# A change to a kernel

A Trainium2 kernel in raw Bass. Each change is traced through the code before it is run; then its result is given, and at the end why.

## The inputs

The reference program's inputs, by name, type and shape:

~~~text
x: float32 [2, 256, 64, 64]
L0_conv_gn_gamma: float32 [256]
L0_conv_gn_beta: float32 [256]
L0_conv_w_qkv: float32 [768, 256]
L0_conv_w_proj: float32 [256, 256]
L0_conv_b_proj: float32 [256]
L1_conv_W: float32 [256, 4]
L1_conv_b: float32 [256]
L2_conv_w1: float32 [64, 256]
L2_conv_bn1_g: float32 [64]
L2_conv_bn1_b: float32 [64]
L2_conv_bn1_m: float32 [64]
L2_conv_bn1_v: float32 [64]
L2_conv_woff: float32 [27, 64, 3, 3]
L2_conv_boff: float32 [27]
L2_conv_w2: float32 [64, 64, 3, 3]
L2_conv_dcn_b: float32 [64]
L2_conv_bn2_g: float32 [64]
L2_conv_bn2_b: float32 [64]
L2_conv_bn2_m: float32 [64]
L2_conv_bn2_v: float32 [64]
L2_conv_w3: float32 [256, 64]
L2_conv_bn3_g: float32 [256]
L2_conv_bn3_b: float32 [256]
L2_conv_bn3_m: float32 [256]
L2_conv_bn3_v: float32 [256]
L3_conv_gn1_g: float32 [256]
L3_conv_gn1_b: float32 [256]
L3_conv_dw1: float32 [256, 1, 7, 7]
L3_conv_pw1: float32 [18, 256, 1, 1]
L3_conv_pwb1: float32 [18]
L3_conv_w1: float32 [256, 256, 3, 3]
L3_conv_b1: float32 [256]
L3_conv_gn2_g: float32 [256]
L3_conv_gn2_b: float32 [256]
L3_conv_dw2: float32 [256, 1, 7, 7]
L3_conv_pw2: float32 [18, 256, 1, 1]
L3_conv_pwb2: float32 [18]
L3_conv_w2: float32 [256, 256, 3, 3]
L3_conv_b2: float32 [256]
~~~

## The kernel

This version passes the check below. Parts that the changes do not touch are left out, as marked.

~~~python
from contextlib import ExitStack
import numpy as np
import concourse.bass as bass
from concourse import mybir
F32, F16, I32 = mybir.dt.float32, mybir.dt.float16, mybir.dt.int32
ALU = mybir.AluOpType
ACT = mybir.ActivationFunctionType
AX = mybir.AxisListType
B, C, H, W = 2, 256, 64, 64
PIX = H * W
CH = C // 128
NT = PIX // 128
# ... lines 13 to 15 left out
CHUNK = 512
NCH = PIX // CHUNK
TY = H + 2
KK = 9
# ... lines 20 to 29 left out
GN0_G, GN0_B, BN3_G, BN3_B, BN3_M, BN3_V, GN1_G, GN1_B, B1, GN2_G, GN2_B, B2 = range(12)
BN1_G, BN1_B, BN1_M, BN1_V, DCN_B, BN2_G, BN2_B, BN2_M, BN2_V = range(9)
def program(nc, x, wqkv, wproj, pos_l, pos_r, vec, vec64, w1, woff, boff, w2, w3, dw, pw, pwb, wd,
            ident, mean32, mean8, sel2, sel3, base2, base3, out):
    ctx = ExitStack()
    with ctx:
        def sb(name, shape, dt=F32):
            return ctx.enter_context(nc.sbuf_tensor(name, shape, dt))
        def sem(name):
            return ctx.enter_context(nc.semaphore(name))
        table64 = nc.dram_tensor("corners64", (TY * TY, 4 * CB), F32, kind="Internal").ap()
        table256 = nc.dram_tensor("corners256", (TY * TY, 4 * C), F32, kind="Internal").ap()
        X = sb("X", [128, CH, PIX])
# ... lines 43 to 60 left out
        bnst = sb("bnst", [128, CH, 8, 6])
# ... lines 62 to 70 left out
        bn3b = sb("bn3b", [128, CH])
# ... lines 72 to 76 left out
        class Carver:
            def __init__(self, start=0):
                self.at = start
            def f32(self, *dims, parts=128, dt=F32):
                n = int(np.prod(dims))
                words = n if dt != F16 else n // 2
                view = arena[0:parts, self.at:self.at + words]
# ... lines 84 to 107 left out
        POSL = [att.f32(2, C, parts=38) for _ in range(2)]
        bot = Carver()
        HP2 = bot.f32(PW2 * PW2, parts=CB)
        STG2 = [bot.f32(CHUNK, parts=CB) for _ in range(2)]
        TS2 = [bot.f32(4, CB) for _ in range(2)]
        T2 = [bot.f32(CHUNK, parts=3 * O2) for _ in range(2)]
# ... lines 114 to 120 left out
        IDX2 = bot.f32(NT + 5, KK, dt=I32)
        IS2 = bot.f32(4, KK, dt=I32)
# ... lines 123 to 125 left out
        H2 = [bot.f32(128, parts=CB) for _ in range(2)]
        dcn = Carver()
        OUT = dcn.f32(CH, PIX)
        hole = dcn.at
        HP7 = dcn.f32(CH, PW7 * PW7)
        after = dcn.at
# ... lines 132 to 134 left out
        T3 = [dcn.f32(CHUNK, parts=7 * O3) for _ in range(2)]
# ... lines 136 to 138 left out
        TAPS = NCH * KK
# ... lines 140 to 152 left out
        ZERO = Carver().f32(4 * C)
        ps = ctx.enter_context(nc.psum_tensor("ps", [128, 8, CHUNK], F32))
        psf = ps[:, :, :].rearrange("p a b -> p (a b)")
        loaded = sem("loaded")
        dve_step = sem("dve_step")
        act_step = sem("act_step")
        pool_step = sem("pool_step")
        zeroed = sem("zeroed")
        base_loaded = sem("base_loaded")
# ... lines 162 to 167 stand in the diff
        aol_free = sem("aol_free")
        unit_ready = sem("unit_ready")
        unit_copied = sem("unit_copied")
        key_cast = sem("key_cast")
        query_cast = sem("query_cast")
        mx_ready = sem("mx_ready")
        mx_done = sem("mx_done")
        mstat_ready = sem("mstat_ready")
        aux_ready = sem("aux_ready")
# ... lines 177 to 207 left out
        is_ready = sem("is_ready")
# ... lines 209 to 213 left out
        e_free = sem("e_free")
# ... lines 215 to 229 left out
        arrived = sem("arrived")
        go_act = sem("go_act")
        go_dve = sem("go_dve")
        go_pe = sem("go_pe")
        go_pool = sem("go_pool")
# ... lines 235 to 241 left out
        def chunk(n):
            return bass.ds(n * CHUNK, CHUNK)
# ... lines 244 to 259 left out
        for g in range(STEPS // 2):
            if rows_in(g) is not None:
                aux.append(("rows", rows_in(g)))
            if sums_in(g) is not None:
# ... lines 264 to 269 left out
        def _(sp):
            def load_x(b):
                for i in range(4):
                    at = slice(i * PIX // 4, (i + 1) * PIX // 4)
                    sp.dma_start(X[:, :, at], x[bass.ds(b, 1), :, at].rearrange("o (a p) n -> p (o a) n", p=128)).then_inc(x_part[i], 16)
# ... lines 275 to 279 left out
            for dst, src in first_loads:
                sp.dma_start(dst, src).then_inc(norm_loaded, 16)
# ... lines 282 to 287 left out
            sp.sem_inc(go_act, 1)
            sp.sem_inc(go_dve, 1)
            sp.sem_inc(go_pe, 1)
            sp.sem_inc(go_pool, 1)
            for dst, src in loads:
                sp.dma_start(dst, src).then_inc(loaded, 16)
# ... lines 294 to 306 left out
            def table_writes(p, n, stage, table, cc):
# ... lines 308 to 310 left out
                for dy in range(2):
                    for dx in range(2):
                        for r in range(2):
                            dst = rows[bass.ds(8 * n + r + 1 - dy, 4, 2), 1 - dx:1 - dx + W, 2 * dy + dx, :]
                            sp.dma_start(dst.rearrange("y x c -> x y c"),
                                             stage[r * W:(r + 1) * W, :, :]).then_inc(ts_free[p], 16)
            for b in range(B):
# ... lines 318 to 325 left out
                sp.sem_inc(go_act, 1)
                sp.sem_inc(go_dve, 1)
                sp.sem_inc(go_pe, 1)
                sp.sem_inc(go_pool, 1)
# ... lines 330 to 334 left out
                with sp.Fori(0, NCH // 2) as n2:
                    for p in range(2):
# ... lines 337 to 339 left out
                        for q in range(2):
                            sp.dma_start(POSL[p][32 * q:32 * q + 6], pos_l[:, bass.ds(2 * n, 2), :]).then_inc(aol_ready[p], 16)
# ... lines 342 to 361 left out
                sp.sem_inc(go_act, 1)
                sp.sem_inc(go_dve, 1)
                sp.sem_inc(go_pe, 1)
                sp.sem_inc(go_pool, 1)
# ... lines 366 to 369 left out
                sp.sem_inc(go_act, 1)
                sp.sem_inc(go_dve, 1)
                sp.sem_inc(go_pe, 1)
                sp.sem_inc(go_pool, 1)
                with sp.Fori(0, NCH // 2) as n2:
# ... lines 375 to 381 left out
                sp.sem_inc(go_act, 1)
                sp.sem_inc(go_dve, 1)
                sp.sem_inc(go_pe, 1)
                sp.sem_inc(go_pool, 1)
# ... lines 386 to 388 left out
                sp.sem_inc(go_act, 1)
                sp.sem_inc(go_dve, 1)
                sp.sem_inc(go_pe, 1)
                sp.sem_inc(go_pool, 1)
                with sp.Fori(0, NT) as t:
                    sp.wait_ge(weighted, 1)
                    sp.sem_inc(weighted, -1)
                    sp.sem_inc(pr_ready, 1)
                    sp.sem_inc(g2_free, 1)
                sp.sem_inc(pr_ready, 1)
                sp.drain().then_inc(arrived, 1)
                sp.wait_ge(arrived, 5)
                sp.sem_inc(arrived, -5)
                sp.sem_inc(go_act, 1)
# ... lines 403 to 415 stand in the diff
                    sp.drain().then_inc(arrived, 1)
                    sp.wait_ge(arrived, 5)
                    sp.sem_inc(arrived, -5)
                    sp.sem_inc(go_act, 1)
                    sp.sem_inc(go_dve, 1)
                    sp.sem_inc(go_pe, 1)
                    sp.sem_inc(go_pool, 1)
                    with sp.Fori(0, NCH // 2) as n2:
# ... lines 424 to 430 left out
                    sp.sem_inc(go_act, 1)
                    sp.sem_inc(go_dve, 1)
                    sp.sem_inc(go_pe, 1)
                    sp.sem_inc(go_pool, 1)
# ... lines 435 to 439 left out
                    sp.sem_inc(go_act, 1)
                    sp.sem_inc(go_dve, 1)
                    sp.sem_inc(go_pe, 1)
                    sp.sem_inc(go_pool, 1)
                    def samples_done():
                        sp.wait_ge(half_done, 1)
                        sp.sem_inc(half_done, -1)
                        sp.sem_inc(acc_free, 1)
                        sp.sem_inc(samp_ready, 1)
                        sp.sem_inc(g_free, 2)
                    def group_done(g):
                        for oh in range(CH):
# ... lines 452 to 457 stand in the diff
                    with sp.Fori(0, 2 * KK) as i:
                        samples_done()
                    with sp.Fori(1, NCH) as g:
                        with sp.Fori(0, 4) as i:
                            samples_done()
                        group_done(g - 1)
                        with sp.Fori(4, 2 * KK) as i:
                            samples_done()
                    sp.sem_inc(samp_ready, 2)
                    group_done(NCH - 1)
                    if layer == 1:
                        sp.wait_ge(fo_sent, 16 * NCH * CH)
                        sp.sem_inc(fo_sent, -16 * NCH * CH)
# ... lines 471 to 473 left out
                    sp.sem_inc(go_act, 1)
                    sp.sem_inc(go_dve, 1)
                    sp.sem_inc(go_pe, 1)
                    sp.sem_inc(go_pool, 1)
        @block.gpsimd
        def _(pool):
# ... lines 480 to 490 left out
            pool.wait_ge(go_pool, 1)
            pool.sem_inc(go_pool, -1)
# ... lines 493 to 499 left out
            for b in range(B):
# ... lines 501 to 510 left out
                pool.wait_ge(go_pool, 1)
                pool.sem_inc(go_pool, -1)
# ... lines 513 to 527 left out
                for n in range(STEPS):
# ... lines 529 to 532 left out
                    if kc == 1:
                        pool.tensor_tensor(SUMS[u % 2][:, 0, :], P[(n - 1) % 4][:, 0, :], P[n % 4][:, 0, :],
                                           ALU.add).then_inc(sum_a, 2)
                    elif kc > 1:
                        pool.wait_ge(sum_a, n)
                        pool.tensor_tensor(SUMS[u % 2][:, 0, :], SUMS[u % 2][:, 0, :], P[n % 4][:, 0, :],
                                           ALU.add).then_inc(sum_a, 1)
# ... lines 540 to 545 left out
                pool.wait_ge(go_pool, 1)
                pool.sem_inc(go_pool, -1)
# ... lines 548 to 550 left out
                pool.memset(IDX2[:, NT:NT + 5, :], 0).then_inc(pool_step, 1)
# ... lines 552 to 554 left out
                pool.wait_ge(go_pool, 1)
                pool.sem_inc(go_pool, -1)
                pool.drain().then_inc(arrived, 1)
                pool.wait_ge(go_pool, 1)
                pool.sem_inc(go_pool, -1)
                pool.drain().then_inc(arrived, 1)
                pool.wait_ge(go_pool, 1)
                pool.sem_inc(go_pool, -1)
                with pool.Fori(0, NT // 4) as t4:
                    for q in range(4):
                        p = q % 2
                        pool.wait_ge(is_ready, 1)
                        pool.sem_inc(is_ready, -1)
                        pool.wait_ge(g2_free, 1)
                        pool.sem_inc(g2_free, -1)
                        for k in range(KK):
                            pool.indirect_dma_start(G2[p][:, k, :], None, table64,
# ... lines 572 to 580 stand in the diff
                for layer in range(2):
                    pool.memset(HP7.rearrange("p a n -> p (a n)"), 0.0).then_inc(pool_step, 1)
                    pool.wait_ge(pool_step, 1)
                    pool.sem_inc(pool_step, -1)
                    pool.memset(IDX3[:, TAPS * 4:], 0).then_inc(pool_step, 1)
                    pool.wait_ge(pool_step, 1)
                    pool.sem_inc(pool_step, -1)
                    pool.memset(W4_3[:, TAPS * 16:], 0.0).then_inc(pool_step, 1)
                    pool.wait_ge(pool_step, 1)
# ... lines 590 to 592 left out
                    pool.wait_ge(go_pool, 1)
                    pool.sem_inc(go_pool, -1)
                    pool.drain().then_inc(arrived, 1)
                    pool.wait_ge(go_pool, 1)
                    pool.sem_inc(go_pool, -1)
                    pool.drain().then_inc(arrived, 1)
                    pool.wait_ge(go_pool, 1)
                    pool.sem_inc(go_pool, -1)
                    with pool.Fori(0, TAPS // 3) as i:
                        for k in range(3):
                            pool.wait_ge(is_ready, 1)
                            pool.sem_inc(is_ready, -1)
                            for t in range(4):
# ... lines 606 to 608 left out
                                pool.indirect_dma_start(
                                    G3[4 * k + t].rearrange("p a c -> p (a c)"), None, table256,
                                    bass.IndirectOffsetOnAxis(ap=IS3[:, k, t:t + 1], axis=0)).then_inc(g_ready[k][t // 2], 16)
                    pool.wait_ge(is_ready, 3)
                    pool.sem_inc(is_ready, -3)
                    pool.drain().then_inc(arrived, 1)
                    pool.wait_ge(go_pool, 1)
                    pool.sem_inc(go_pool, -1)
        @block.tensor
        def _(pe):
            mm, tr = nc.tensor.matmul, nc.tensor.transpose
            pe.drain().then_inc(arrived, 1)
            pe.wait_ge(go_pe, 1)
            pe.sem_inc(go_pe, -1)
# ... lines 623 to 627 left out
            def offset_conv(table, img, halves, pw_, ksize, wts, tbuf, no, sel, written_out=False):
                ko = ksize * no
                n = 4 * pw_
                def rows(blk, p):
                    pe.wait_ge(image_ready, 1)
                    pe.sem_inc(image_ready, -1)
                    for j in range(2):
                        first = True
                        for half in range(halves):
                            for ky in range(ksize):
                                last = mm(ps[0:ko, 2 + 2 * p + j, 0:n], wts(half, ky),
                                          img(half)[:, bass.ds((8 * blk + 4 * j + ky) * pw_, n)],
# ... lines 640 to 659 left out
                if written_out:
                    for n2 in range(NCH // 2 - 2):
                        two(n2)
                else:
                    with pe.Fori(0, NCH // 2 - 2) as n2:
                        two(n2)
                for p in range(2):
                    table(NCH - 2 + p, p)
                    rows(NCH - 3 + p, 1 - p)
                    shifted(p)
                rows(NCH - 1, 1)
                shifted(0)
                shifted(1)
            for b in range(B):
                gn_means(mean32_s)
                pe.drain().then_inc(arrived, 1)
                pe.wait_ge(go_pe, 1)
                pe.sem_inc(go_pe, -1)
                def unit(i):
# ... lines 679 to 681 left out
                    if kind == "v":
                        for k in range(2):
                            t = 2 * c + k
                            for half in range(CH):
                                last = mm(ps[:, i % 4, k * C:(k + 1) * C], X[:, half, t * 128:(t + 1) * 128],
                                          wqkv_s[:, half, 2 * C:3 * C], start=(half == 0), stop=(half == CH - 1))
                    else:
                        at = "qk".index(kind) * C + pair * 128
                        for half in range(CH):
                            last = mm(ps[:, i % 4, :], wqkv_s[:, half, at:at + 128],
                                      X[:, half, c * CHUNK:(c + 1) * CHUNK], start=(half == 0), stop=(half == CH - 1))
# ... lines 693 to 758 left out
                for g in range(STEPS // 2):
# ... lines 760 to 765 left out
                    if rows_in(g) is not None:
# ... lines 767 to 770 left out
                    if sums_in(g) is not None:
# ... lines 772 to 776 left out
                for n2 in range(NCH // 2):
                    for p in range(2):
# ... lines 779 to 783 left out
                        for oh in range(CH):
                            for half in range(CH):
                                mm(ps[:, 2 * p + oh, :], wproj_s[:, half, oh * 128:(oh + 1) * 128],
                                   QF[half][:, chunk(2 * n2 + p)], start=(half == 0), stop=False)
                        for k in range(2):
                            for oh in range(CH):
                                group = slice(32 * oh, 32 * oh + 6)
                                last = mm(ps[:, 2 * p + oh, k * C:(k + 1) * C], POSL[p][group, k, oh * 128:(oh + 1) * 128],
                                          pos_r_s[group, :], start=False, stop=(k == 1), tile_position=(32 * oh, 0))
                        last.then_inc(proj_ready, 2)
                pe.drain().then_inc(arrived, 1)
                pe.wait_ge(go_pe, 1)
                pe.sem_inc(go_pe, -1)
                pe.drain().then_inc(arrived, 1)
                pe.wait_ge(go_pe, 1)
                pe.sem_inc(go_pe, -1)
                def conv1(n):
                    pe.wait_ge(h1_free, 2)
                    pe.sem_inc(h1_free, -2)
                    for half in range(CH):
                        for q in range(2):
                            last = mm(ps[q * CB:(q + 1) * CB, 0, :], w1_s[:, half, :], X[:, half, chunk(n + q)],
                                      start=(half == 0), stop=(half == CH - 1), tile_position=(0, q * CB))
                    last.then_inc(h1_ready, 2)
                def table2(n, p):
# ... lines 809 to 816 left out
                    if p == 1 and n < NCH - 1:
# ... lines 818 to 822 left out
                pe.wait_ge(go_pe, 1)
                pe.sem_inc(go_pe, -1)
                pe.drain().then_inc(arrived, 1)
                pe.wait_ge(go_pe, 1)
                pe.sem_inc(go_pe, -1)
# ... lines 828 to 837 left out
                def mixed(p):
# ... lines 839 to 847 left out
                    pe.wait_ge(e_free, 1)
                    pe.sem_inc(e_free, -1)
                    for oh in range(CH):
                        last = mm(ps[:, 3 + p, oh * 128:(oh + 1) * 128], w3_s[:, oh * 128:(oh + 1) * 128],
                                  H2[p], start=True, stop=True)
                    last.then_inc(e_ready, 1)
                summed(0)
                with pe.Fori(0, NT // 2) as t2:
                    for p in range(2):
                        summed(1 - p)
                        mixed(p)
                pe.wait_ge(smt_ready, 2)
                pe.sem_inc(smt_ready, -2)
# ... lines 861 to 869 stand in the diff
                    pe.wait_ge(go_pe, 1)
                    pe.sem_inc(go_pe, -1)
                    def table3(n, p):
                        pe.wait_ge(stage_ready, 2)
                        pe.sem_inc(stage_ready, -2)
                        pe.wait_ge(tp_free, 1)
                        pe.sem_inc(tp_free, -1)
                        for t in range(4):
                            for half in range(CH):
# ... lines 879 to 884 left out
                    pe.wait_ge(go_pe, 1)
                    pe.sem_inc(go_pe, -1)
                    pe.drain().then_inc(arrived, 1)
                    pe.wait_ge(go_pe, 1)
                    pe.sem_inc(go_pe, -1)
# ... lines 890 to 898 left out
                    def tap(k):
# ... lines 900 to 902 left out
                        for oh in range(CH):
                            for half in range(CH):
                                last = mm(ps[:, 6 + oh, :],
                                          WD[:, k, half, oh * 128:(oh + 1) * 128], ST[k % 3][:, half, :],
# ... lines 907 to 912 left out
                    with pe.Fori(0, NCH) as g:
# ... lines 914 to 919 left out
                    pe.wait_ge(go_pe, 1)
                    pe.sem_inc(go_pe, -1)
        @block.scalar
        def _(act):
            af = nc.scalar.activation
            act.drain().then_inc(arrived, 1)
            act.wait_ge(go_act, 1)
            act.sem_inc(go_act, -1)
            def normed_chunks(norm):
                norm(0, 0)
                norm(1, 1)
                with act.Fori(0, NCH // 2 - 1) as n2:
# ... lines 932 to 934 left out
            for b in range(B):
                act.wait_ge(scalar_in, 1)
                act.sem_inc(scalar_in, -1)
                af(X[:, 1, :], X[:, 1, :], ACT.Identity, scale=gsc[:, 1:2], bias=gbi[:, 1:2]).then_inc(act_step, 1)
                act.wait_ge(act_step, 1)
                act.sem_inc(act_step, -1)
                act.drain().then_inc(arrived, 1)
                act.wait_ge(go_act, 1)
                act.sem_inc(go_act, -1)
                def row_copy(i):
                    act.wait_ge(aux_ready, aux_at[("rows", i)] + 1)
                    af(MROW[i // 4 % 2][:, i % 4 * 128:(i % 4 + 1) * 128], ps[:, 7, 0:128], ACT.Copy,
                       scale=1.0 / (HALF_SCALE ** 2 * ROW_COEF)).then_inc(aux_done, 1)
                def sums_copy(u):
# ... lines 949 to 951 left out
                    af(RC, ps[:, 7, :], ACT.Copy).then_inc(aux_done, 1)
                def weights(n):
# ... lines 954 to 958 left out
                    af(P[n % 4].rearrange("p h q -> p (h q)"),
                       ps[:, 2 * (n % 2):2 * (n % 2) + 2, :].rearrange("p h q -> p (h q)"),
                       ACT.Exp, scale=float(D) ** -0.5).then_inc(p_ready, 1)
                def raw_output(u):
# ... lines 963 to 965 left out
                    af(ORAW[u % 2], ps[:, 6, :], ACT.Copy).then_inc(o_done, 1)
                def unit_copy(i):
# ... lines 968 to 973 left out
                    af(to, ps[:, i % 4, :], ACT.Copy).then_inc(unit_copied, 1)
# ... lines 975 to 981 left out
                for g in range(STEPS // 2):
                    weights(2 * g)
                    weights(2 * g + 1)
                    if rows_in(g) is not None:
                        row_copy(rows_in(g))
                    if sums_in(g) is not None:
# ... lines 988 to 993 left out
                act.wait_ge(go_act, 1)
                act.sem_inc(go_act, -1)
                act.drain().then_inc(arrived, 1)
                act.wait_ge(go_act, 1)
                act.sem_inc(go_act, -1)
                def norm2(n, p):
# ... lines 1000 to 1004 left out
                    af(STG2[p], ps[half, 0, :], ACT.Relu, scale=bnf1[half, 0:1], bias=bnf1[half, 1:2]).then_inc(stage_ready, 1)
                    af(HP2.rearrange("p (y x) -> p y x", y=PW2)[:, bass.ds(8 * n + 1, 8), 1:1 + W],
                            ps[half, 0, :].rearrange("p (y x) -> p y x", x=W), ACT.Relu,
                            scale=bnf1[half, 0:1], bias=bnf1[half, 1:2]).then_inc(act_step, 1)
                    act.wait_ge(act_step, 1)
                    act.sem_inc(act_step, -1)
# ... lines 1011 to 1015 left out
                act.wait_ge(go_act, 1)
                act.sem_inc(go_act, -1)
                af(MASK2, OFF2[:, :, O3:O2], ACT.Sigmoid).then_inc(mask_ready, 1)
                act.drain().then_inc(arrived, 1)
                act.wait_ge(go_act, 1)
                act.sem_inc(go_act, -1)
                def staged2(t, q):
                    p = q % 2
                    act.wait_ge(smt_ps, 1)
                    act.sem_inc(smt_ps, -1)
                    act.sem_inc(pr_free, 1)
                    af(SMT2[p][:, 0:4, :].rearrange("p a b -> p (a b)"), ps[:, 6 * p, :],
# ... lines 1028 to 1048 stand in the diff
                for layer in range(2):
                    src = X[:, :, :] if layer == 0 else OUT
                    act.drain().then_inc(arrived, 1)
                    act.wait_ge(go_act, 1)
                    act.sem_inc(go_act, -1)
                    def norm3(n, p):
                        act.wait_ge(stage_free, 1)
                        act.sem_inc(stage_free, -1)
                        for half in range(CH):
                            af(STG3[p][:, half, :], src[:, half, chunk(n)], ACT.Relu,
                                   scale=gsc[:, half:half + 1], bias=gbi[:, half:half + 1]).then_inc(stage_ready, 1)
                        for half in range(CH):
                            padded = HP7[:, half, :].rearrange("p (y x) -> p y x", y=PW7)
                            af(padded[:, bass.ds(8 * n + 3, 8), 3:3 + W],
                                   src[:, half, chunk(n)].rearrange("p (y x) -> p y x", x=W), ACT.Relu,
                                   scale=gsc[:, half:half + 1], bias=gbi[:, half:half + 1]).then_inc(act_step, 1)
                        act.wait_ge(act_step, 2)
                        act.sem_inc(act_step, -2)
# ... lines 1067 to 1070 left out
                    act.wait_ge(go_act, 1)
                    act.sem_inc(go_act, -1)
                    act.drain().then_inc(arrived, 1)
                    act.wait_ge(go_act, 1)
                    act.sem_inc(go_act, -1)
                    def weights(j, k):
                        af(WS3[:, k, :], W4_3[:, bass.ds(j * 16, 16)], ACT.Copy).then_inc(act_step, 1)
                    def products(i, k):
                        act.wait_ge(act_step, 1)
                        act.sem_inc(act_step, -1)
                        for h in range(2):
                            act.wait_ge(acc_free, 1)
                            act.sem_inc(acc_free, -1)
                            act.wait_ge(g_ready[k][h], (i + 1 + (2 * b + layer) * (TAPS // 3)) * 32)
                            act.sem_inc(gathers_seen, 1)
                            for t in (2 * h, 2 * h + 1):
                                af(ps[:, h, (t % 2) * C:(t % 2 + 1) * C], G3[4 * k + t][:, 0, :], ACT.Copy,
                                       scale=WS3[:, k, 4 * t:4 * t + 1]).then_inc(prod_ready, 1)
                        weights(3 * i + k + 1, (k + 1) % 3)
                        af(IS3[:, k, :], IDX3[:, bass.ds((3 * i + k + 3) * 4, 4)], ACT.Copy).then_inc(is_ready, 1)
                    def staged(k):
# ... lines 1092 to 1095 left out
                        for half in range(CH):
                            af(ST[k][:, half, :], ps[:, 2 + half, :], ACT.Copy).then_inc(st_ready, 1)
                    def output(g):
                        for oh in range(CH):
                            act.wait_ge(o_ready, 1)
                            act.sem_inc(o_ready, -1)
                            if oh == CH - 1:
                                act.sem_inc(st_free, 1)
                            af(OUT[:, oh, chunk(g)], ps[:, 6 + oh, :], ACT.Identity,
                                    bias=vec_s[:, B1, oh:oh + 1]).then_inc(evicted, 1)
                    def three(i, begins=False, evict=None):
                        for k in range(3):
                            products(i, k)
                            if k > 0 or not begins:
                                staged((k - 1) % 3)
                            if k == 1 and evict is not None and layer == 0:
                                output(evict)
                    weights(0, 0)
                    af(IS3.rearrange("p a t -> p (a t)"), IDX3[:, 0:12], ACT.Copy).then_inc(is_ready, 3)
                    three(0, begins=True)
                    with act.Fori(1, 3) as k3:
                        three(k3)
                    with act.Fori(1, NCH) as g:
                        three(3 * g, evict=g - 1)
                        with act.Fori(1, 3) as k3:
                            three(3 * g + k3)
                    staged(2)
                    if layer == 0:
                        output(NCH - 1)
                    act.wait_ge(act_step, 1)
                    act.sem_inc(act_step, -1)
# ... lines 1127 to 1129 left out
                    act.wait_ge(go_act, 1)
                    act.sem_inc(go_act, -1)
        @block.vector
        def _(dve):
# ... lines 1134 to 1142 left out
            dve.sem_inc(e_free, 2)
# ... lines 1144 to 1150 left out
            dve.wait_ge(go_dve, 1)
            dve.sem_inc(go_dve, -1)
            def fold(sc, bi, g, bb, m, var, extra=None):
                v.tensor_scalar(sc, var, EPS, None, ALU.add).then_inc(dve_step, 1)
# ... lines 1155 to 1162 left out
                if extra is None:
# ... lines 1164 to 1169 left out
                else:
# ... lines 1171 to 1173 left out
                    v.tensor_tensor(bi, bi, sc, ALU.mult).then_inc(dve_step, 1)
                    dve.wait_ge(dve_step, 1)
                    dve.sem_inc(dve_step, -1)
                    v.tensor_tensor(bi, bi, bb, ALU.add).then_inc(dve_step, 1)
                    dve.wait_ge(dve_step, 1)
                    dve.sem_inc(dve_step, -1)
            def col(i):
                return vec64_s[:, i:i + 1]
            fold(bnf[:, 0:1], bnf[:, 1:2], col(BN1_G), col(BN1_B), col(BN1_M), col(BN1_V))
# ... lines 1183 to 1198 stand in the diff
                dve.wait_ge(dve_step, 1)
                dve.sem_inc(dve_step, -1)
                v.tensor_tensor(gsq[:, :], mv[:, :, 0], mv[:, :, 0], ALU.mult).then_inc(dve_step, 1)
                dve.wait_ge(dve_step, 1)
                dve.sem_inc(dve_step, -1)
                v.tensor_tensor(mv[:, :, 1], mv[:, :, 1], gsq[:, :], ALU.add).then_inc(dve_step, 1)
                dve.wait_ge(dve_step, 1)
                dve.sem_inc(dve_step, -1)
                dve.sem_inc(gn_stat, 1)
# ... lines 1208 to 1218 left out
                v.tensor_scalar(grs[:, :], gvar[:, :], EPS, None, ALU.add).then_inc(dve_step, 1)
# ... lines 1220 to 1224 left out
                v.tensor_tensor(gsc[:, :], grs[:, :], vec_s[:, gamma, :], ALU.mult).then_inc(dve_step, 1)
# ... lines 1226 to 1230 left out
                v.tensor_tensor(gbi[:, :], vec_s[:, beta, :], gtm[:, :], ALU.subtract).then_inc(dve_step, 1)
                dve.wait_ge(dve_step, 1)
                dve.sem_inc(dve_step, -1)
            def table_and_offsets(stage, pv, off, base, ksize, pw_, tbuf, sel, no):
# ... lines 1235 to 1245 left out
                def block(blk, p):
                    for kx in range(ksize):
                        for j in range(2):
# ... lines 1249 to 1258 left out
                            else:
                                ins = v.scalar_tensor_tensor(rows, moved, sel[:, kx:kx + 1], rows,
                                                             op0=ALU.mult, op1=ALU.add)
                            ins.then_inc(chain if kx < ksize - 1 else t_ready, 1)
                    dve.sem_inc(chain, -2 * (ksize - 1))
                    at = bass.ds(blk * 4 * no, 4 * no)
                    dve.wait_ge(off_ready, 1)
                    dve.sem_inc(off_ready, -1)
                    v.tensor_tensor(off.rearrange("p a b -> p (a b)")[:, at], ps[:, 6 + p, 0:4 * no],
                                        base.rearrange("p a b -> p (a b)")[:, at], ALU.add).then_inc(off_free, 1)
                tiles(0)
                tiles(1)
                with dve.Fori(0, NCH // 2 - 1) as n2:
# ... lines 1272 to 1274 left out
                for p in range(2):
                    block(NCH - 2 + p, p)
            def corners(off, co, fr, fl, w4, idx, sorted_by, mask=None):
# ... lines 1278 to 1299 left out
                v.scalar_tensor_tensor(co[:, :, 0:KK], fl2[:, :, :, 0], float(TY), fl2[:, :, :, 1],
                                            op0=ALU.mult, op1=ALU.add).then_inc(dve_step, 1)
# ... lines 1302 to 1306 left out
                v.tensor_scalar(co, fr, -1.0, 1.0, ALU.mult, ALU.add).then_inc(dve_step, 1)
                dve.wait_ge(dve_step, 1)
                dve.sem_inc(dve_step, -1)
                if mask is not None:
# ... lines 1311 to 1317 left out
                dve.wait_ge(dve_step, 1)
                dve.sem_inc(dve_step, -1)
                v.tensor_tensor(w4(1), sorted_by(cy[:, :, :, 0]), sorted_by(fy[:, :, :, 1]), ALU.mult).then_inc(dve_step, 1)
                dve.wait_ge(dve_step, 1)
                dve.sem_inc(dve_step, -1)
                v.tensor_tensor(w4(2), sorted_by(fy[:, :, :, 0]), sorted_by(cy[:, :, :, 1]), ALU.mult).then_inc(dve_step, 1)
                dve.wait_ge(dve_step, 1)
                dve.sem_inc(dve_step, -1)
                v.tensor_tensor(w4(3), sorted_by(fy[:, :, :, 0]), sorted_by(fy[:, :, :, 1]), ALU.mult).then_inc(dve_step, 1)
# ... lines 1327 to 1333 stand in the diff
                dve.sem_inc(dve_step, -1)
                dve.drain().then_inc(arrived, 1)
                dve.wait_ge(go_dve, 1)
                dve.sem_inc(go_dve, -1)
                def cast_keys(i):
                    _, pair, c = units[i]
                    dve.wait_ge(unit_copied, i + 1)
                    v.tensor_scalar(KH[pair][:, c * CHUNK:(c + 1) * CHUNK], KF[pair][:, c * CHUNK:(c + 1) * CHUNK],
                                    HALF_SCALE, None, ALU.mult).then_inc(key_cast, 1)
                def maximum(m):
# ... lines 1344 to 1347 left out
                    v.tensor_reduce(mxp[i % 2][:, :, j], ps[:, 4:6, :], AX.X, ALU.max).then_inc(mx_done, 1)
# ... lines 1349 to 1353 left out
                    v.tensor_reduce(MSTAT.rearrange("p (h a) -> p h a", h=2)[:, :, 0], mxp[i % 2], AX.X, ALU.max,
                                    negate=True).then_inc(mstat_ready, 1)
                def add_b(n):
# ... lines 1357 to 1362 left out
                    if kc == 1:
                        v.tensor_tensor(SUMS[u % 2][:, 1, :], P[(n - 1) % 4][:, 1, :], P[n % 4][:, 1, :],
                                        ALU.add).then_inc(sum_b, 2)
                    else:
                        dve.wait_ge(sum_b, n)
                        v.tensor_tensor(SUMS[u % 2][:, 1, :], SUMS[u % 2][:, 1, :], P[n % 4][:, 1, :],
                                        ALU.add).then_inc(sum_b, 1)
# ... lines 1370 to 1395 left out
                with dve.Fori(0, NCH // 2) as n2:
                    for p in range(2):
                        for oh in range(CH):
                            at = chunk(2 * n2 + p)
                            dve.wait_ge(proj_ready, 1)
                            dve.sem_inc(proj_ready, -1)
                            if oh == CH - 1:
                                dve.sem_inc(aol_free, 1)
                            v.tensor_tensor(X[:, oh, at], ps[:, 2 * p + oh, :], X[:, oh, at], ALU.add).then_inc(proj_free, 1)
                dve.drain().then_inc(arrived, 1)
                dve.wait_ge(go_dve, 1)
                dve.sem_inc(go_dve, -1)
                dve.wait_ge(base_loaded, 16)
                dve.sem_inc(base_loaded, -16)
                v.tensor_tensor(BASE2, BASE2, boff_s[:, :].unsqueeze(1).to_broadcast([128, NT, O2]), ALU.add).then_inc(dve_step, 1)
# ... lines 1411 to 1413 left out
                dve.wait_ge(go_dve, 1)
                dve.sem_inc(go_dve, -1)
                table_and_offsets(TS2, ps[:, 1, 0:4 * CB], OFF2, BASE2, 3, PW2, T2, sel2_s, O2)
                dve.drain().then_inc(arrived, 1)
                dve.wait_ge(go_dve, 1)
                dve.sem_inc(go_dve, -1)
                corners(OFF2, CO2, FR2, FL2, lambda c: W4_2[:, :, :, c], IDX2[:, 0:NT, :], lambda ap: ap, MASK2)
                dve.drain().then_inc(arrived, 1)
                dve.wait_ge(go_dve, 1)
                dve.sem_inc(go_dve, -1)
                def weigh(t, turn, p):
                    w = ps[:, 5, p * KK * 4:(p + 1) * KK * 4]
                    v.tensor_copy(w, W4_2.rearrange("p a k c -> p (a k c)")[:, bass.ds(t * KK * 4, KK * 4)]).then_inc(dve_step, 1)
                    dve.wait_ge(dve_step, 1)
                    dve.sem_inc(dve_step, -1)
                    dve.wait_ge(pr_free, 1)
                    dve.sem_inc(pr_free, -1)
                    dve.wait_ge(g2_ready[p], (turn + 1 + b * (NT // 2)) * 16 * KK)
                    dve.sem_inc(gathers_seen, 1)
                    v.tensor_tensor(PR2[p].rearrange("p q (k c) -> p k q c", k=KK),
                                    G2[p].rearrange("p k (q c) -> p k q c", q=4),
                                    w.rearrange("p (k q) -> p k q", q=4).unsqueeze(3).to_broadcast([128, KK, 4, CB]),
                                    ALU.mult).then_inc(weighted, 1)
                def residual(t, p):
                    dve.wait_ge(e_ready, 1)
                    dve.sem_inc(e_ready, -1)
                    at = bass.ds(t * 128, 128)
                    for oh in range(CH):
# ... lines 1442 to 1468 stand in the diff
                                             pw_s[:, layer, half, :].unsqueeze(1).to_broadcast([128, 49, O3]),
                                             ALU.mult).then_inc(dve_step, 1)
                        dve.wait_ge(dve_step, 1)
                        dve.sem_inc(dve_step, -1)
                    dve.drain().then_inc(arrived, 1)
                    dve.wait_ge(go_dve, 1)
                    dve.sem_inc(go_dve, -1)
                    dve.wait_ge(wd_loaded, 32)
                    v.tensor_tensor(BASE3, BASE3, pwb_s[:, layer, :].unsqueeze(1).to_broadcast([128, NT, O3]),
                                         ALU.add).then_inc(dve_step, 1)
# ... lines 1479 to 1482 left out
                    dve.wait_ge(go_dve, 1)
                    dve.sem_inc(go_dve, -1)
                    corners(OFF3, OFF3, FR3, FL3,
                            lambda c: W4_3[:, 0:TAPS * 16].rearrange("p (g k t c) -> p c g t k", g=NCH, k=KK, t=4)[:, c],
                            IDX3[:, 0:TAPS * 4].rearrange("p (g k t) -> p g t k", g=NCH, k=KK),
                            lambda ap: ap.rearrange("p (g t) k -> p g t k", g=NCH))
                    dve.drain().then_inc(arrived, 1)
                    dve.wait_ge(go_dve, 1)
                    dve.sem_inc(go_dve, -1)
                    def output(g):
                        for oh in range(CH):
                            dve.wait_ge(o_ready, 1)
                            dve.sem_inc(o_ready, -1)
                            if oh == CH - 1:
                                dve.sem_inc(st_free, 1)
                            v.scalar_tensor_tensor(OUT[:, oh, chunk(g)], ps[:, 6 + oh, :],
                                                   vec_s[:, B2, oh:oh + 1], X[:, oh, chunk(g)],
                                                   op0=ALU.add, op1=ALU.add).then_inc(evicted, 1)
                    def sampled(k, h):
                        dve.wait_ge(prod_ready, 2)
                        dve.sem_inc(prod_ready, -2)
                        for corner in range(1, 4):
                            for t in (2 * h, 2 * h + 1):
# ... lines 1506 to 1508 left out
                                last = v.scalar_tensor_tensor(SAMP[k][:, t, :] if corner == 3 else acc,
                                                              G3[4 * k + t][:, corner, :],
                                                              WS3[:, k, 4 * t + corner:4 * t + corner + 1], acc,
                                                              op0=ALU.mult, op1=ALU.add)
                                if corner < 3:
                                    last.then_inc(chain, 1)
                        last.then_inc(half_done, 1)
                        dve.sem_inc(chain, -4)
                    def three(evict=None):
                        for k in range(3):
                            sampled(k, 0)
# ... lines 1520 to 1533 stand in the diff
def constants():
    ident = np.eye(128, dtype=np.float32)
    mean32 = np.kron(np.eye(4), np.full((32, 32), 1 / 32)).astype(np.float32)
    mean8 = np.kron(np.eye(16), np.full((8, 8), 1 / 8)).astype(np.float32)
    sel2 = np.zeros((3 * O2, 3 + O2), np.float32)
    sel3 = np.zeros((7 * O3, 7 + O3), np.float32)
    for sel, ks, no in ((sel2, 3, O2), (sel3, 7, O3)):
        for kx in range(ks):
# ... lines 1542 to 1598 left out
~~~

## The check

Each version is built for the chip and then run in the instruction-level simulator with its race detector on. The run must end, and the outputs must be finite and agree with the reference within bounds. A version can fail by a data race, a semaphore race, a deadlock, NaN or inf, wrong values, a read of memory that it has not written, or a refusal by the build. The simulator fills memory that was never written with NaN and refuses most reads of bytes that still belong to an earlier tile.

## Change 1, to the kernel above

~~~diff
--- before.py
+++ after.py
@@ -162,6 +162,9 @@
         x_part = [sem(f"x_part{i}") for i in range(4)]
         norm_loaded = sem("norm_loaded")
         gn_stat = sem("gn_stat")
+        chunk_summed = sem("chunk_summed")
+        chunk_final = sem("chunk_final")
+        out_written = sem("out_written")
         gn_mean = sem("gn_mean")
         aol_ready0 = sem("aol_ready0")
         aol_ready1 = sem("aol_ready1")
@@ -403,13 +406,6 @@
                 sp.sem_inc(go_dve, 1)
                 sp.sem_inc(go_pe, 1)
                 sp.sem_inc(go_pool, 1)
-                sp.drain().then_inc(arrived, 1)
-                sp.wait_ge(arrived, 5)
-                sp.sem_inc(arrived, -5)
-                sp.sem_inc(go_act, 1)
-                sp.sem_inc(go_dve, 1)
-                sp.sem_inc(go_pe, 1)
-                sp.sem_inc(go_pool, 1)
                 for layer in range(2):
                     sp.dma_start(WD, wd[layer]).then_inc(wd_loaded, 16)
                     sp.dma_start(BASE3, base3).then_inc(wd_loaded, 16)
@@ -452,6 +448,8 @@
                             sp.wait_ge(evicted, 1)
                             sp.sem_inc(evicted, -1)
                             sp.sem_inc(o_free, 1)
+                            if layer == 0:
+                                sp.sem_inc(out_written, 1)
                             if layer == 1:
                                 sp.dma_start(out[bass.ds(b, 1), oh * 128:(oh + 1) * 128, chunk(g)]
                                                  .rearrange("o p n -> p (o n)"), OUT[:, oh, chunk(g)]).then_inc(fo_sent, 16)
@@ -572,9 +570,6 @@
                                                     bass.IndirectOffsetOnAxis(ap=IS2[:, q, k:k + 1], axis=0)).then_inc(g2_ready[p], 16)
                 pool.wait_ge(is_ready, 5)
                 pool.sem_inc(is_ready, -5)
-                pool.drain().then_inc(arrived, 1)
-                pool.wait_ge(go_pool, 1)
-                pool.sem_inc(go_pool, -1)
                 pool.drain().then_inc(arrived, 1)
                 pool.wait_ge(go_pool, 1)
                 pool.sem_inc(go_pool, -1)
@@ -861,9 +856,6 @@
                 pe.drain().then_inc(arrived, 1)
                 pe.wait_ge(go_pe, 1)
                 pe.sem_inc(go_pe, -1)
-                pe.drain().then_inc(arrived, 1)
-                pe.wait_ge(go_pe, 1)
-                pe.sem_inc(go_pe, -1)
                 for layer in range(2):
                     gn_means(mean8_s)
                     pe.drain().then_inc(arrived, 1)
@@ -1028,21 +1020,27 @@
                        ACT.Copy).then_inc(smt_ready, 1)
                     af(SMT2[p][0:CB, 4, :], ps[0:CB, 6 * p + 1, 0:128], ACT.Copy).then_inc(smt_ready, 1)
                     af(IS2[:, q, :], IDX2[:, bass.ds(t + 4, 1), :].rearrange("p a k -> p (a k)"), ACT.Copy).then_inc(is_ready, 1)
-                af(IS2.rearrange("p a k -> p (a k)"), IDX2[:, 0:4, :].rearrange("p a k -> p (a k)"), ACT.Copy).then_inc(is_ready, 4)
-                staged2(0, 0)
-                with act.Fori(0, NT // 4) as t4:
+                def final(c):
+                    act.wait_ge(chunk_summed, 1)
+                    act.sem_inc(chunk_summed, -1)
+                    for oh in range(CH):
+                        last = af(X[:, oh, chunk(c)], X[:, oh, chunk(c)], ACT.Relu, bias=bn3b[:, oh:oh + 1])
+                    last.then_inc(chunk_final, 1)
+                def four(t4, done=None):
                     for q in range(4):
                         p = q % 2
                         staged2(4 * t4 + q + 1, (q + 1) % 4)
                         act.wait_ge(d_ready, 1)
                         act.sem_inc(d_ready, -1)
                         af(H2[p], ps[0:CB, 2, 0:128], ACT.Relu, scale=bnf[:, 2:3], bias=bnf[:, 3:4]).then_inc(h2_ready, 1)
-                act.drain().then_inc(arrived, 1)
-                act.wait_ge(go_act, 1)
-                act.sem_inc(go_act, -1)
-                af(X[:, 0, :], X[:, 0, :], ACT.Relu, bias=bn3b[:, 0:1]).then_inc(act_step, 1)
-                act.wait_ge(act_step, 1)
-                act.sem_inc(act_step, -1)
+                        if q == 2 and done is not None:
+                            final(done)
+                af(IS2.rearrange("p a k -> p (a k)"), IDX2[:, 0:4, :].rearrange("p a k -> p (a k)"), ACT.Copy).then_inc(is_ready, 4)
+                staged2(0, 0)
+                four(0)
+                with act.Fori(1, NT // 4) as t4:
+                    four(t4, t4 - 1)
+                final(NCH - 1)
                 act.drain().then_inc(arrived, 1)
                 act.wait_ge(go_act, 1)
                 act.sem_inc(go_act, -1)
@@ -1183,16 +1181,11 @@
             fold(bnf[:, 2:3], bnf[:, 3:4], col(BN2_G), col(BN2_B), col(BN2_M), col(BN2_V), col(DCN_B))
             fold(bn3s[:, :], bn3b[:, :], vec_s[:, BN3_G, :], vec_s[:, BN3_B, :], vec_s[:, BN3_M, :],
                  vec_s[:, BN3_V, :])
-            def group_norm(src, gamma, beta, parts=()):
-                for c in range(8):
-                    if parts and c % 2 == 0:
-                        dve.wait_ge(parts[c // 2], 16)
-                        dve.sem_inc(parts[c // 2], -16)
-                    for half in range(CH):
-                        last = v.bn_stats(bnst[:, half, c, :], src[:, half, c * 512:(c + 1) * 512])
-                last.then_inc(dve_step, 1)
-                dve.wait_ge(dve_step, 1)
-                dve.sem_inc(dve_step, -1)
+            def statistics(src, c):
+                for half in range(CH):
+                    last = v.bn_stats(bnst[:, half, bass.ds(c, 1), :].rearrange("p a b -> p (a b)"), src[:, half, chunk(c)])
+                return last
+            def group_norm(gamma, beta):
                 for half in range(CH):
                     last = v.bn_aggr(mv[:, half, :], bnst[:, half, :, :].rearrange("p a b -> p (a b)"))
                 last.then_inc(dve_step, 1)
@@ -1327,7 +1320,15 @@
                 dve.wait_ge(dve_step, 1)
                 dve.sem_inc(dve_step, -1)
             for b in range(B):
-                group_norm(X[:, :, :], GN0_G, GN0_B, x_part)
+                for c in range(8):
+                    if c % 2 == 0:
+                        dve.wait_ge(x_part[c // 2], 16)
+                        dve.sem_inc(x_part[c // 2], -16)
+                    last = statistics(X, c)
+                last.then_inc(dve_step, 1)
+                dve.wait_ge(dve_step, 1)
+                dve.sem_inc(dve_step, -1)
+                group_norm(GN0_G, GN0_B)
                 dve.sem_inc(scalar_in, 1)
                 v.tensor_scalar(X[:, 0, :], X[:, 0, :], gsc[:, 0:1], gbi[:, 0:1], ALU.mult, ALU.add).then_inc(dve_step, 1)
                 dve.wait_ge(dve_step, 1)
@@ -1442,27 +1443,41 @@
                         last = v.scalar_tensor_tensor(X[:, oh, at], ps[:, 3 + p, oh * 128:(oh + 1) * 128],
                                                       bn3s[:, oh:oh + 1], X[:, oh, at], op0=ALU.mult, op1=ALU.add)
                     last.then_inc(e_free, 1)
+                def chunk_statistics(c):
+                    dve.wait_ge(chunk_final, 1)
+                    dve.sem_inc(chunk_final, -1)
+                    return statistics(X, c)
+                def four(t4, done=None):
+                    for q in range(4):
+                        weigh(4 * t4 + 2 + q, 2 * t4 + 1 + q // 2, q % 2)
+                        residual(4 * t4 + q, q % 2)
+                        if q == 2 and done is not None:
+                            chunk_statistics(done)
+                    dve.wait_ge(e_free, 2)
+                    dve.sem_inc(chunk_summed, 1)
                 weigh(0, 0, 0)
                 weigh(1, 0, 1)
-                with dve.Fori(0, NT // 2 - 1) as t2:
-                    for p in range(2):
-                        weigh(2 * t2 + 2 + p, t2 + 1, p)
-                        residual(2 * t2 + p, p)
+                four(0)
+                with dve.Fori(1, NT // 4 - 1) as t4:
+                    four(t4, t4 - 1)
+                for p in range(2):
+                    weigh(NT - 2 + p, NT // 2 - 1, p)
+                    residual(NT - 4 + p, p)
+                chunk_statistics(NCH - 2)
                 residual(NT - 2, 0)
                 residual(NT - 1, 1)
+                dve.wait_ge(e_free, 2)
+                dve.sem_inc(chunk_summed, 1)
                 dve.wait_ge(pr_free, 3)
                 dve.sem_inc(pr_free, -1)
-                dve.drain().then_inc(arrived, 1)
-                dve.wait_ge(go_dve, 1)
-                dve.sem_inc(go_dve, -1)
-                v.tensor_scalar(X[:, 1, :], X[:, 1, :], bn3b[:, 1:2], 0.0, ALU.add, ALU.max).then_inc(dve_step, 1)
+                chunk_statistics(NCH - 1).then_inc(dve_step, 1)
                 dve.wait_ge(dve_step, 1)
                 dve.sem_inc(dve_step, -1)
                 dve.drain().then_inc(arrived, 1)
                 dve.wait_ge(go_dve, 1)
                 dve.sem_inc(go_dve, -1)
                 for layer in range(2):
-                    group_norm(X[:, :, :] if layer == 0 else OUT, (GN1_G, GN2_G)[layer], (GN1_B, GN2_B)[layer])
+                    group_norm((GN1_G, GN2_G)[layer], (GN1_B, GN2_B)[layer])
                     for half in range(CH):
                         v.tensor_tensor(WO[:, half, :, :].rearrange("p a (b o) -> p (a b) o", o=O3),
                                              dw_s[:, layer, half, :].unsqueeze(2).to_broadcast([128, 49, O3]),
@@ -1520,14 +1535,24 @@
                             if k == 1 and evict is not None and layer == 1:
                                 output(evict)
                             sampled(k, 1)
+                    def out_statistics(c):
+                        dve.wait_ge(out_written, CH)
+                        dve.sem_inc(out_written, -CH)
+                        return statistics(OUT, c)
                     with dve.Fori(0, 3) as k3:
                         three()
                     with dve.Fori(1, NCH) as g:
                         three(evict=g - 1)
-                        with dve.Fori(1, 3) as k3:
-                            three()
+                        three()
+                        if layer == 0:
+                            out_statistics(g - 1)
+                        three()
                     if layer == 1:
                         output(NCH - 1)
+                    else:
+                        out_statistics(NCH - 1).then_inc(dve_step, 1)
+                        dve.wait_ge(dve_step, 1)
+                        dve.sem_inc(dve_step, -1)
                     dve.drain().then_inc(arrived, 1)
                     dve.wait_ge(go_dve, 1)
                     dve.sem_inc(go_dve, -1)
~~~

### Trace

**Step 1. Hunks in order.**
- Semaphores: adds `chunk_summed`, `chunk_final`, `out_written`.
- SP: drops one drain/arrived/go round before the layer loop. `group_done` adds `sp.sem_inc(out_written, 1)` in layer 0.
- Pool and PE: each drops one barrier.
- ACT: the whole-half ReLU on `X[:, 0, :]` and one barrier go. `final(c)` works on `X[:, oh, chunk(c)]`, between `chunk_summed` and `chunk_final`, inside `four`.
- DVE: `group_norm` loses its statistics. `statistics(src, c)` writes one chunk of `bnst`, and the first norm is expanded inline.
- DVE: the weigh/residual loop becomes `four`, with a new `dve.wait_ge(e_free, 2)` twice, `chunk_summed` increments and `chunk_statistics`. The half-1 ReLU and one barrier go.
- DVE: layer 0 gains `out_statistics`, and the inner Fori is unrolled.

**Step 2. Do the barrier counts still agree?** SP had two rounds and keeps one. Pool and PE drop one drain/wait each. ACT had drain, ReLU, drain and now has one drain after `final(NCH - 1)`. DVE had drain, `tensor_scalar`, drain and now has one after `chunk_statistics(NCH - 1)`. Each round still receives five `arrived` increments and sends four go signals.

**Step 3. Are all tiles and chunks covered?** NT = 32, NCH = 8, with four 128-pixel tiles per chunk.
- `four(0)`: weigh 2,3,4,5 and residual 0,1,2,3. Turns are 1,1,2,2, matching tile // 2.
- `four(3, 2)`: weigh 14 to 17, residual 12 to 15, statistics of chunk 2 after residual(14).
- Fori(1, 7) ends with `four(6, 5)`: weigh 26 to 29, residual 24 to 27.
- Tail: weigh 30, 31 at turn 15 with residual 28, 29; then statistics of chunk 6; then residual 30, 31 and statistics of chunk 7.

ACT finalises chunks 0 to 6 in four(1) to four(7), then chunk 7. Eight `chunk_summed` meet eight `chunk_final`. The counts match.

**Step 4. Can the chunk handshake itself block?** In ACT `four(1, 0)`, `final(0)` follows H2 of tile 6. `chunk_summed` for chunk 0 comes at the end of DVE's `four(0)`, well before. DVE's `chunk_statistics(0)` follows residual(6), which needs H2(6), and ACT reaches `final(0)` directly after that. `staged2(7)` before H2(6) needs weigh(7), DVE's q=1, already issued. In the tail, `final(6)` follows H2(30), which needs `staged2(31)` and so weigh(31), and weigh(31) precedes `chunk_statistics(NCH - 2)`. No cycle lies in these two semaphores.

**Step 5. Is X safe between DVE and ACT?** `sem_inc` is a sequencer operation, and the Trainium skill's PSUM page says such an increment is no completion signal for engine work. So `chunk_summed` needs a real completion wait before it. The residual's `last.then_inc(e_free, 1)` is the completion, and `dve.wait_ge(e_free, 2)` is the wait meant to see it. The question is whether that wait is well founded, since `e_free` is PE's credit counter.

**Step 6. Who moves e_free?** DVE starts it with `dve.sem_inc(e_free, 2)` and adds one per residual. PE does `pe.wait_ge(e_free, 1)` and `pe.sem_inc(e_free, -1)` in each `mixed`. With R residuals complete and M mixed tiles having taken a credit, the value is 2 + R − M.

At the new wait, residual(3) has been issued after its `e_ready`, so M is at least 4. A value of 2 then requires R at least 4, so the wait cannot pass too early. If M is 4 the value reaches 2 when residual(3) completes.

**Step 7. Can PE take a fifth credit before DVE's wait sees 2?** PE runs `summed(1 - p)` then `mixed(p)`, so mixed(4) follows summed(5). summed(5) needs weigh(5), which DVE issues before residual(3). ACT, after four(0), enters four(1): `staged2(5, ...)`, then H2 for tile 4. It does not meet `final` until after q=2. Thus nothing holds H2(4) or the `mixed(4)` credit behind DVE's wait. Its `wait_ge(e_free, 1)` can be met by residual(2), which leaves 1 when M is 4.

If PE takes that credit first, the count is 0, residual(3) makes it 1, and DVE waits for 2. The next increment is residual(4), behind this wait on the same queue, so it would hang. If PE takes it after residual(3) but before DVE samples, the value goes 2 then 1, with the same result. If DVE samples first, it goes on.

**Step 8. Which order is usual?** After weigh(5), the route to mixed(4)'s credit goes through summed(5) on PE, several ACT copies, H2(4) and matmuls. Residual(3) is two 128-column operations directly behind weigh(5), provided `e_ready` for tile 3 is there. Tile 3 precedes tile 4 on PE, so residual(3) usually wins. The hang is possible on a schedule, not certain. What is certain is the missing order: PE's decrement for tile 4 is ordered neither before nor after DVE's `wait_ge(e_free, 2)`. The same holds at tiles 8, 12 and on to 28. That is the stated form of a semaphore race, and the detector need not await the bad timing.

**Step 9. The tail wait.** After residual(31), all 32 mixed tiles have taken credits before their `e_ready`, and the value settles at 2 with no later PE decrement in this phase. This one is ordered.

**Step 10. Remaining statistics accesses.** In `final`, only the second activation increments. ScalarE is strict FIFO by the Trainium skill's PSUM page, and both activations write separate halves, so the last completion carries the first. `bn_stats` reads SBUF fp32 and writes six words of `bnst`; all eight chunks are written before `group_norm`, and `dve_step` closes the last one.

**Step 11. Layer 0 output.** ACT `output(g-1)` raises `evicted` twice. SP forwards each into `out_written` after four samples of group g. DVE waits for 2 after twelve sampled halves, so SP has its four. ACT's output sits in `three(3*g)` at k == 1, also earlier. The last chunk follows `group_done(NCH - 1)`. DVE takes CH each time, 16 in all for 8 chunks. Layer 1 neither increments nor waits. No block arises.

**Step 12. Weighing.** Buffers, chunks, barriers and the new semaphores hold together. The weak place is `dve.wait_ge(e_free, 2)` in `four`, a second waiter on a counter that PE decrements without order against it. First met is in `four(0)`, against PE's credit for tile 4. A semaphore race is forecast; a hang is the less likely face of the same fault, and a pass remains only if the detector ignores such a decrement.

Verdict before the run: it fails with a semaphore race (chance of passing: 22 in 100).

### Result

The version failed with a semaphore race.

~~~text
SemaphoreRace: PE (I-11880) decrements semaphore 165:e_free from 2 to 1 and is not ordered after DVE (I-34189)'s wait for it >= 2, which this update can make false again after DVE (I-34187) (incremented it to 2) met it: on hardware the wait may pass before that, after it, or never.
~~~

## Trying a fix

Step 8 found it. PE (I-11880) is the credit decrement in `mixed`, taking `e_free` from 2 to 1; DVE (I-34189) is `dve.wait_ge(e_free, 2)` in `four`; DVE (I-34187) is a residual's increment. Completion can be shown here by a semaphore that PE never decrements.

~~~diff
--- before.py
+++ after.py
@@ -1443,5 +1443,8 @@
                         last = v.scalar_tensor_tensor(X[:, oh, at], ps[:, 3 + p, oh * 128:(oh + 1) * 128],
                                                       bn3s[:, oh:oh + 1], X[:, oh, at], op0=ALU.mult, op1=ALU.add)
-                    last.then_inc(e_free, 1)
+                    last.then_inc(dve_step, 1)
+                    dve.wait_ge(dve_step, 1)
+                    dve.sem_inc(dve_step, -1)
+                    dve.sem_inc(e_free, 1)
                 def chunk_statistics(c):
                     dve.wait_ge(chunk_final, 1)
@@ -1454,5 +1457,4 @@
                         if q == 2 and done is not None:
                             chunk_statistics(done)
-                    dve.wait_ge(e_free, 2)
                     dve.sem_inc(chunk_summed, 1)
                 weigh(0, 0, 0)
@@ -1467,5 +1469,4 @@
                 residual(NT - 2, 0)
                 residual(NT - 1, 1)
-                dve.wait_ge(e_free, 2)
                 dve.sem_inc(chunk_summed, 1)
                 dve.wait_ge(pr_free, 3)
~~~

Each residual now completes into `dve_step`, which DVE alone raises and lowers here. Only then does DVE give PE its credit, and `chunk_summed` follows in program order. PE is the only waiter left on `e_free`, whose total stays 2 + R − M. The new wait depends only on the residual itself, so no cycle arises. The main risk is a data race hidden until now: the new chunk statistics and the removed barriers were not all exercised before the message. Chance of passing: 85 in 100.

The patched version passed the check.

The run confirms that the race on `e_free` is gone and that no other fault showed in the check; the patched version was not run on a chip. The patch cures the fault but adds more order than needed. In each pass of the batch loop all 32 residuals now stop DVE until they complete, though only the eight that end a chunk need it, so DVE gives up issuing the next operation behind the other 24. Removing the tail wait was not tested alone.

## Why change 1 failed

The rule comes from the message: an update that can make a met wait false must be ordered after that wait. Before the change, the printed lines had only PE wait on `e_free`, and a drain barrier ordered X before the ReLU.

A chip could be harmed: the counter arithmetic allows a hang there (not run).

The trace in hindsight. The forecast was right for the right cause. Step 7 decided it: the order in which the value "goes 2 then 1" is the decrement reported. Step 6's formula 2 + R − M and its reading that the wait cannot pass too early hold on recount. Steps 7 and 8 passed over unprinted lines of `mixed` and `summed`, which could have held an order; the message settles that the decrement is not ordered after the wait. The first result settles step 12's doubt whether the detector ignores such a decrement: it does not. Step 8's guess that residual(3) usually wins agrees with the increment to 2 coming before the decrement. Neither run tests step 9's claim that the tail wait is ordered, since the patched version has no such wait; it rests on the count and on the phase ending there. The pass agrees with steps 2 to 4, 10 and 11 on the barriers, chunk coverage, handshakes and statistics.

To carry over. When a change adds a wait for at least a count on a counter that another engine lowers, look for each decrement that can take the count back below the threshold: if it is ordered neither before nor after that wait, the threshold can be undone before it is seen.
